# Two transformer layers: cross-attention with convolution, routed experts, masked cross-attention, ternary MLP

A Trainium2 kernel in raw Bass, and a series of changes to it. Each change is traced through the code, then its result is given.

The kernel runs its phases (`setup`, `convolution`, `route`, `experts`, `attention`, `mlp`) as separate `nc.Block()` programs, each with one hand-written queue per engine. The residual stream stays in SBUF as `g.x_all`, 16 batches of 128 rows by 256, and all matmuls and transposes share the eight PSUM banks of `g.bank`. Within a block only counted semaphores order the engines: a producer attaches `then_inc` to its last instruction and a consumer waits for a count computed from the batch and unit index. Attention pipelines the batches in groups of four, with the last group unrolled in Python so that the ternary rounding of the MLP weights fits between its units. The MLP then normalises rows, multiplies by the ternary weights with a squared ReLU between, and adds the scaled result back to `g.x_all`.

## The inputs

The reference program's inputs, by name, type and shape:

~~~text
x: float32 [16, 128, 256]
ctx_2048: float32 [16, 128, 256]
mask_Bx1x2048_fk1: float32 [16, 1, 256]
L0_xattn_ssm_kernel: float32 [16, 256]
L0_xattn_D: float32 [16]
L0_ffn_wa: float32 [256, 16]
L0_ffn_rg: float32 [16, 256, 128]
L0_ffn_rgb: float32 [16, 128]
L0_ffn_rw1: float32 [16, 256, 128]
L0_ffn_rb1: float32 [16, 128]
L0_ffn_rw2: float32 [16, 128, 256]
L0_ffn_rb2: float32 [16, 256]
L0_ffn_sg: float32 [2, 256, 128]
L0_ffn_sgb: float32 [2, 128]
L0_ffn_sw1: float32 [2, 256, 128]
L0_ffn_sb1: float32 [2, 128]
L0_ffn_sw2: float32 [2, 128, 256]
L0_ffn_sb2: float32 [2, 256]
L1_xattn_Wq: float32 [128, 128]
L1_xattn_bq: float32 [128]
L1_xattn_Wk: float32 [128, 128]
L1_xattn_bk: float32 [128]
L1_xattn_Wv: float32 [128, 128]
L1_xattn_bv: float32 [128]
L1_ffn_W_fc: float32 [1024, 256]
L1_ffn_W_proj: float32 [256, 1024]
~~~

## The kernel

This version passes the check below. Parts that the changes do not touch are left out, as marked.

~~~python
from contextlib import ExitStack
import concourse.bass as bass
from concourse import mybir
F32 = mybir.dt.float32
BF16 = mybir.dt.bfloat16
U32 = mybir.dt.uint32
ALU = mybir.AluOpType
ACT = mybir.ActivationFunctionType
AX_X = mybir.AxisListType.X
P = 128
B = 16
L = 256
H = 16
HD = 8
E = 16
SH = 2
F = 128
HID = 1024
KB = L // P
HB = HID // P
GROUP = 64
EPS = 1e-5
NEG = 1e6
DMA = 16
NBUF = 4
PAIRS = H // 2
HR = 64
SLOTS_Q = (0, 1, 2, 0, 1, 0)
SLOTS_K = (0, 0, 0, 1, 1, 2)
NSLOT = len(SLOTS_Q)
TW = L + P
VR = 168
VB = VR - HD
PM = 4
class Shared:
    pass
def build(nc, a, out):
    with ExitStack() as top:
        def sb(ctx, name, shape, dt=F32):
            return ctx.enter_context(nc.sbuf_tensor(name, shape, dt))
        def sem(name):
            return top.enter_context(nc.semaphore(name))
        g = Shared()
        g.bank = top.enter_context(nc.psum_tensor("bank", [P, 8, 512], F32))
# ... lines 45 to 55 left out
        with ExitStack() as att:
            c = AttentionSetup(nc, sb, sem, g, a, att)
            with ExitStack() as ph:
                NE = E + SH
# ... lines 60 to 92 left out
def row_root(nc, act, g, stats_ok, root_ok):
    act.wait_ge(stats_ok, 2 * B)
    nc.scalar.activation(g.rstd[:, :, :], g.mv[:, :, 1:2], ACT.Sqrt, bias=g.epsc[:, :]).then_inc(root_ok, 1)
def row_rstd(nc, dve, g, root_ok, rstd_ok):
    dve.wait_ge(root_ok, 1)
    nc.vector.reciprocal(g.rstd[:, :, :], g.rstd[:, :, :]).then_inc(rstd_ok, 1)
    dve.wait_ge(rstd_ok, 1)
def past(b, n):
    return not isinstance(b, int) or b >= n
def setup(nc, sb, sem, g, a):
    kpad_dram = nc.dram_tensor("kpad_dram", (H, 512), F32, kind="Internal").ap()
# ... lines 104 to 114 left out
            def _(sp):
                sp.wait_ge(kpad_zero, 1)
                sp.dma_start(kpad[:, P - 1:P - 1 + L], a["L0_xattn_ssm_kernel"]).then_inc(ker_in, DMA)
                sp.dma_start(dcol[:, :], a["L0_xattn_D"].rearrange("(h o) -> h o", o=1)).then_inc(ker_in, DMA)
                for n in range(4):
                    sp.dma_start(g.x_all[:, 4 * n:4 * n + 4, :],
                                 a["x"][4 * n:4 * n + 4].rearrange("b p l -> p b l")).then_inc(x_in, DMA)
                sp.wait_ge(kpad_ok, 1)
                sp.dma_start(kpad_dram, kpad[:, :]).then_inc(kpad_out, DMA)
                sp.wait_ge(kpad_out, DMA)
                hankel = bass.AP(kpad_dram.tensor, 0, [[1, P], [512, H], [1, L]])
                sp.dma_start(hank[:, :, :], hankel).then_inc(hank_in, DMA)
                sp.wait_ge(x_in, 4 * DMA)
            @block.gpsimd
            def _(pool):
                nc.gpsimd.memset(kpad[:, :], 0.0).then_inc(kpad_zero, 1)
                nc.gpsimd.memset(g.ident[:, :], 0.0)
                nc.gpsimd.memset(flip[:, :], 0.0).then_inc(eye_zero, 1)
                pool.wait_ge(eye_zero, 1)
                nc.gpsimd.affine_select(out=g.ident[:, :], in_=g.ident[:, :], compare_op=ALU.not_equal, fill=1.0,
                                        base=0, pattern=[[-1, P]], channel_multiplier=1)
                nc.gpsimd.affine_select(out=flip[:, :], in_=flip[:, :], compare_op=ALU.not_equal, fill=1.0,
                                        base=-(P - 1), pattern=[[1, P]], channel_multiplier=1).then_inc(eye_ok, 1)
            @block.vector
            def _(dve):
                nc.vector.memset(g.epsc[:, :], EPS)
                dve.wait_ge(ker_in, 2 * DMA)
                nc.vector.tensor_tensor(kpad[:, P - 1:P], kpad[:, P - 1:P], dcol[:, :], ALU.add).then_inc(kpad_ok, 1)
                for n in range(H // 2):
                    dve.wait_ge(flipped, n + 1)
                    ps = g.bank[:, n, :].rearrange("p (h l) -> p h l", h=2)
                    nc.vector.tensor_copy(g.tmat[:, 2 * n:2 * n + 2, 0:L], ps)
                    nc.vector.tensor_copy(g.tmat[:, 2 * n:2 * n + 2, L:TW], ps[:, :, 0:P])
            @block.tensor
            def _(pe):
                pe.wait_ge(eye_ok, 1)
                pe.wait_ge(hank_in, DMA)
                for n in range(H // 2):
                    nc.tensor.matmul(g.bank[:, n, :], flip[:, :],
                                     hank[:, 2 * n:2 * n + 2, :].rearrange("p h l -> p (h l)"),
                                     start=True, stop=True).then_inc(flipped, 1)
# ... lines 156 to 167 left out
RUNS = ((0, 3), (3, 2), (5, 1))
N_STACK = 2 * len(RUNS)
def convolution(nc, sb, sem, g, a):
    ctx_dram = a["ctx_2048"].rearrange("b p l -> p b l")
    q_dram = nc.dram_tensor("a_q_dram", (2, 2, 3, HD, PAIRS, 2 * L), BF16, kind="Internal").ap()
    k_dram = nc.dram_tensor("a_k_dram", (2, 2, 3, HD, PAIRS, 2 * L), BF16, kind="Internal").ap()
    with ExitStack() as ph:
# ... lines 175 to 192 left out
        NU = PAIRS
        NQ = NU // 2
        STEPS = B // 2
        with nc.Block() as block:
            @block.sync
            def _(sp):
                def place(i, w):
                    j = 2 * i + w
                    sp.wait_ge(zeroed, 2)
                    sp.wait_ge(parts_ok, j + 1)
                    spill(sp, qpart[:, w], q_dram[w], spilled[w])
                    spill(sp, kpart[:, w], k_dram[w], spilled[2 + w])
                    sp.wait_ge(spilled[w], 6 * DMA * (i + 1))
                    stack(sp, q_dram[w], lambda e: qs[:, w], SLOTS_Q, stacked[w], 2 * L)
                    sp.wait_ge(spilled[2 + w], 6 * DMA * (i + 1))
                    stack(sp, k_dram[w], lambda e: kz[:, w, e], SLOTS_K, stacked[w], 2 * L)
                place(0, 0)
                place(0, 1)
                with sp.Fori(1, STEPS // 2) as i:
                    place(i, 0)
                    place(i, 1)
            @block.gpsimd
            def _(pool):
                def load(i, w):
                    j = 2 * i + w
                    if past(j, 2):
                        pool.wait_ge(turned, j - 1)
                        pool.wait_ge(parts_ok, j - 1)
                    pool.dma_start(ctx_sb[:, w, :].rearrange("p (b l) -> p b l", b=2),
                                   ctx_dram[:, bass.ds(2 * j, 2), :]).then_inc(ctx_in[w], DMA)
                def split(i, w):
                    j = 2 * i + w
                    pool.wait_ge(high_ok, 2 * (j + 1))
                    nc.gpsimd.tensor_tensor(rest[:, w, 0, :], xn[:, w, :], qpart[:, w, 0, :], ALU.subtract).then_inc(rest_ok, 1)
                    nc.gpsimd.tensor_tensor(rest[:, w, 1, :], ctx_sb[:, w, :], kpart[:, w, 0, :], ALU.subtract).then_inc(rest_ok, 1)
                    pool.wait_ge(mid_ok, 2 * (j + 1))
                    if past(j, 2):
                        pool.wait_ge(scored, 2 * NU * (j - 1))
                    nc.gpsimd.tensor_tensor(qpart[:, w, 2, :], rest[:, w, 0, :], qpart[:, w, 1, :], ALU.subtract)
                    nc.gpsimd.tensor_tensor(kpart[:, w, 2, :], rest[:, w, 1, :], kpart[:, w, 1, :], ALU.subtract).then_inc(parts_ok, 1)
# ... lines 233 to 249 left out
            def _(act):
                row_root(nc, act, g, stats_ok, root_ok)
                def prep(i, w):
                    j = 2 * i + w
                    act.wait_ge(xn_ok, 2 * (j + 1))
                    act.wait_ge(ctx_in[w], DMA * (i + 1))
                    if past(j, 2):
# ... lines 257 to 263 left out
                    act.wait_ge(zeroed, 2)
                    act.wait_ge(turned, j + 1)
                    if past(j, 2):
                        act.wait_ge(gathered, 2 * NQ * (j - 1))
# ... lines 268 to 281 left out
            def _(dve):
                row_stats(nc, dve, g, stats_ok)
                row_rstd(nc, dve, g, root_ok, rstd_ok)
                def norm(i, w):
# ... lines 286 to 288 left out
                    for v in range(2):
                        b = 2 * j + v
                        nc.vector.tensor_scalar(xn[:, w, L * v:L * v + L], g.x_all[:, b, :], g.mv[:, b, 0:1],
                                                g.rstd[:, b, :], ALU.subtract, ALU.mult).then_inc(xn_ok, 1)
                def masks(i, w, v):
                    b = 2 * (2 * i + w) + v
# ... lines 295 to 318 left out
            def _(pe):
                def turn(i, w):
                    j = 2 * i + w
                    pe.wait_ge(ctx_in[w], DMA * (i + 1))
                    if past(j, 1):
                        pe.wait_ge(vz_ok, j)
                    for n in range(2 * KB):
                        t = nc.tensor.transpose(g.bank[:, 7, P * n:P * n + P], ctx_sb[:, w, P * n:P * n + P], g.ident[:, :])
                    t.then_inc(turned, 1)
                def scores(i, w, v, n):
                    b = 2 * (2 * i + w) + v
                    if n == 0 and v == 0:
                        pe.wait_ge(stacked[w], 2 * N_STACK * DMA * (i + 1))
                    if past(b, 1) or n >= 3:
                        pe.wait_ge(masked, NU * b + (n - 2 if n >= 3 else 0))
                    s, pair = 2 * (n % 3), UNIT_PAIR[n]
                    for e in range(2):
# ... lines 336 to 378 left out
UNIT_PAIR = tuple(r + 4 * j for r in range(4) for j in range(2))
class AttentionSetup:
    def __init__(self, nc, sb, sem, g, a, ph):
# ... lines 382 to 392 left out
        self.aug_dram = nc.dram_tensor("c_aug_dram", (B, 2, AUG, L), BF16, kind="Internal").ap()
# ... lines 394 to 399 left out
    def mask_scratch(self, sb, ph):
        self.mwork = sb(ph, "c_mwork", [B, 2, L])
        self.aug = sb(ph, "c_aug", [B, 2, AUG, L], BF16)
    def load(self, sp):
        a = self.a
        sp.dma_start(self.mrow[:, :], a["mask_Bx1x2048_fk1"].rearrange("b o l -> b (o l)")).then_inc(self.mrow_in, DMA)
        for n, w in enumerate("qkv"):
            sp.dma_start(self.w_in[:, n, :], a["L1_xattn_W" + w]).then_inc(self.weights_in, DMA)
        for n, w in enumerate("qk"):
            sp.dma_start(self.bias[:, n:n + 1], a["L1_xattn_b" + w].rearrange("(c o) -> c o", o=1)).then_inc(self.weights_in, DMA)
        sp.dma_start(self.bv[:, :], a["L1_xattn_bv"].rearrange("(o c) -> o c", o=1)).then_inc(self.weights_in, DMA)
    def turn(self, pe):
        nc, g = self.nc, self.g
        pe.wait_ge(self.weights_in, 6 * DMA)
        for n in range(3):
            nc.tensor.transpose(g.bank[:, 4, P * n:P * n + P], self.w_in[:, n, :], g.ident[:, :])
        pe.wait_ge(self.mrow_in, DMA)
        for k in range(KB):
            t = nc.tensor.transpose(g.bank[:, 5, B * k:B * k + B], self.mrow[:, P * k:P * k + P], g.ident[0:B, 0:B])
        t.then_inc(self.w_turned, 1)
    def keep(self, act):
        nc, g = self.nc, self.g
        act.wait_ge(self.w_turned, 1)
        nc.scalar.mul(self.wt[:, 0, :], g.bank[:, 4, 0:P], SCALE)
        nc.scalar.copy(self.wt[:, 1:3, :], g.bank[:, 4, P:3 * P].rearrange("p (n c) -> p n c", n=2))
        nc.scalar.copy(self.mask_col[:, :, :], g.bank[:, 5, 0:KB * B].rearrange("p (k b) -> p k b", k=KB)).then_inc(self.w_ok, 1)
        act.wait_ge(self.weights_in, 6 * DMA)
        nc.scalar.mul(self.bias[:, 0:1], self.bias[:, 0:1], SCALE).then_inc(self.w_ok, 1)
    def clear(self, pool):
        nc, g = self.nc, self.g
        nc.gpsimd.memset(self.one_row[:, :], 1.0).then_inc(self.const_ok, 1)
        nc.gpsimd.memset(self.ones[:, :, :], 0.0).then_inc(self.const_ok, 1)
        pool.wait_ge(self.const_ok, 2)
        for r in range(4):
            nc.gpsimd.memset(self.ones[:, r, HD * r:HD * r + HD], 1.0).then_inc(self.const_ok, 1)
        nc.gpsimd.tensor_copy(self.identb[:, :], g.ident[:, :]).then_inc(self.const_ok, 1)
        nc.gpsimd.memset(self.kz[:, :, :, :, :].rearrange("p n e a l -> p (n e a l)").bitcast(U32), 0).then_inc(self.zeroed, 1)
        nc.gpsimd.memset(self.vz[:, :, :, :].rearrange("p n k v -> p (n k v)").bitcast(U32), 0).then_inc(self.zeroed, 1)
# ... lines 438 to 464 left out
SCALE = 1.0 / float(HD) ** 0.5
AUG = 3 + NSLOT
def route(nc, sb, sem, g, a, c):
    xnt = g.xnt
    with ExitStack() as ph:
# ... lines 470 to 488 left out
        with nc.Block() as block:
            @block.sync
            def _(sp):
                sp.dma_start(wa[:, :, :], a["L0_ffn_wa"].rearrange("(k p) e -> p k e", p=P)).then_inc(wa_in, DMA)
                c.load(sp)
                for n in range(4):
                    es = slice(4 * n, 4 * n + 4)
                    sp.dma_start(g.wg[:, es], a["L0_ffn_rg"][es].rearrange("e (k p) f -> p e k f", p=P)).then_inc(g.w_in, DMA)
                    sp.dma_start(g.w1[:, es], a["L0_ffn_rw1"][es].rearrange("e (k p) f -> p e k f", p=P)).then_inc(g.w_in, DMA)
                    sp.dma_start(g.w2[:, es], a["L0_ffn_rw2"][es].rearrange("e p d -> p e d")).then_inc(g.w_in, DMA)
                sp.dma_start(g.wg[:, E:E + SH], a["L0_ffn_sg"].rearrange("e (k p) f -> p e k f", p=P)).then_inc(g.w_in, DMA)
                sp.dma_start(g.w1[:, E:E + SH], a["L0_ffn_sw1"].rearrange("e (k p) f -> p e k f", p=P)).then_inc(g.w_in, DMA)
                sp.dma_start(g.w2[:, E:E + SH], a["L0_ffn_sw2"].rearrange("e p d -> p e d")).then_inc(g.w_in, DMA)
                sp.dma_start(g.b2[CT:CT + E, :], a["L0_ffn_rb2"]).then_inc(g.w_in, DMA)
                sp.dma_start(g.b2[CT + E:CT + E + SH, :], a["L0_ffn_sb2"]).then_inc(g.w_in, DMA)
                for n, (r, s) in enumerate((("L0_ffn_rgb", "L0_ffn_sgb"), ("L0_ffn_rb1", "L0_ffn_sb1"))):
                    sp.dma_start(g.brow[0:E, n, :], a[r]).then_inc(g.b_in, DMA)
                    sp.dma_start(g.brow[E:E + SH, n, :], a[s]).then_inc(g.b_in, DMA)
            @block.gpsimd
            def _(pool):
                nc.gpsimd.iota(count[:, :], pattern=[[1, E]], base=0, channel_multiplier=0).then_inc(const_ok, 1)
                nc.gpsimd.memset(cw[:, :, :], 0.0).then_inc(const_ok, 1)
                def residual(i, u):
                    b = 2 * i + u
                    pool.wait_ge(xn_ok, b + 1)
                    nc.gpsimd.tensor_tensor(g.x_all[:, b, :], g.x_all[:, b, :], xn[:, u, :], ALU.add).then_inc(added, 1)
                with pool.Fori(0, B // 2) as i:
                    residual(i, 0)
                    residual(i, 1)
            @block.scalar
            def _(act):
                c.keep(act)
                row_root(nc, act, g, stats_ok, root_ok)
                def copies(i, u):
                    b = 2 * i + u
                    act.wait_ge(turned, b + 1)
                    if past(b, 2):
                        act.wait_ge(logged, b - 1)
                    ps = g.bank[:, u, 0:L].rearrange("p (k t) -> p k t", k=KB)
                    nc.scalar.copy(xt[:, u, :, :], ps)
                    nc.scalar.copy(xnt[:, :, bass.ds(b * P, P)], ps).then_inc(xt_ok, 1)
                copies(0, 0)
                copies(0, 1)
                with act.Fori(1, B // 2) as i:
                    copies(i, 0)
                    copies(i, 1)
                act.wait_ge(lg_ok, B)
                nc.scalar.activation(prob[:, :, :], best[:, :, 0:2], ACT.Sigmoid).then_inc(prob_ok, 1)
                for n in range(4):
                    act.wait_ge(cw_turned, n + 1)
                    nc.scalar.copy(g.cparts[0:CT, 512 * n:512 * n + 512], g.bank[0:CT, 4 + n, :])
                    nc.scalar.copy(g.cfull[CT:P, 512 * n:512 * n + 512], g.bank[CT:P, 4 + n, :])
                act.wait_ge(cw_turned, 6)
                nc.scalar.copy(g.bcol[:, 0, :], g.bank[:, 0, 0:E + SH])
                nc.scalar.copy(g.bcol[:, 1, :], g.bank[:, 1, 0:E + SH])
            @block.vector
            def _(dve):
                row_stats(nc, dve, g, stats_ok)
                row_rstd(nc, dve, g, root_ok, rstd_ok)
                def norm(i, u):
                    b = 2 * i + u
                    if past(b, 2):
                        dve.wait_ge(turned, b - 1)
                        dve.wait_ge(added, b - 1)
                    nc.vector.tensor_scalar(xn[:, u, :], g.x_all[:, b, :], g.mv[:, b, 0:1], g.rstd[:, b, :],
                                            ALU.subtract, ALU.mult).then_inc(xn_ok, 1)
                def top(i, u):
                    b = 2 * i + u
                    dve.wait_ge(logged, b + 1)
                    nc.vector.tensor_copy(lg[:, b, :], g.bank[:, 2 + u, 0:E]).then_inc(chain, 1)
                def turns(i, last=False):
                    norm(i, 1)
                    top(i, 0)
                    if not last:
                        norm(i + 1, 0)
                    top(i, 1)
# ... lines 565 to 576 left out
                def then(ins):
                    steps[0] += 1
                    ins.then_inc(chain, 1)
                    dve.wait_ge(chain, steps[0])
                dve.wait_ge(const_ok, 2)
                dve.wait_ge(lg_ok, 2 * B)
                then(nc.vector.tensor_copy(atf[:, :, :], at[:, :, 0:2]))
# ... lines 584 to 606 left out
            def _(pe):
                def turn(i, u):
                    b = 2 * i + u
                    pe.wait_ge(xn_ok, b + 1)
                    if past(b, 2):
                        pe.wait_ge(xt_ok, b - 1)
                    for k in range(KB):
                        t = nc.tensor.transpose(g.bank[:, u, P * k:P * k + P], xn[:, u, P * k:P * k + P], g.ident[:, :])
                    t.then_inc(turned, 1)
                def logits(i, u):
                    b = 2 * i + u
                    pe.wait_ge(xt_ok, b + 1)
                    if past(b, 2):
                        pe.wait_ge(chain, b - 1)
                    for k in range(KB):
                        mm = nc.tensor.matmul(g.bank[:, 2 + u, 0:E], xt[:, u, k, :], wa[:, k, :], start=(k == 0), stop=(k == KB - 1))
                    mm.then_inc(logged, 1)
                def turns(i, last=False):
                    turn(i, 1)
                    logits(i, 0)
                    if not last:
                        turn(i + 1, 0)
                    logits(i, 1)
                c.turn(pe)
                pe.wait_ge(wa_in, DMA)
                turn(0, 0)
                turns(0)
                with pe.Fori(1, B // 2 - 1) as i:
                    turns(i)
                turns(B // 2 - 1, last=True)
                pe.wait_ge(chain, B + CHAIN)
                pe.wait_ge(c.w_ok, 1)
                for n in range(4):
                    for m in range(4):
                        t = nc.tensor.transpose(g.bank[:, 4 + n, P * m:P * m + P], cw[:, 4 * n + m, :], g.ident[:, :])
                    t.then_inc(cw_turned, 1)
                pe.wait_ge(g.b_in, 4 * DMA)
                for n in range(2):
                    t = nc.tensor.transpose(g.bank[:, n, 0:E + SH], g.brow[0:E + SH, n, :], g.ident[0:E + SH, 0:E + SH])
                    t.then_inc(cw_turned, 1)
CT = 96
CHAIN = 16
def experts(nc, sb, sem, g, a, c):
    TG = 4
    NT = TG * P
    NE = E + SH
    with ExitStack() as ph:
# ... lines 654 to 660 left out
        RING, YR = 2, 3
        with nc.Block() as block:
            @block.sync
            def _(sp):
                c.send(sp)
            @block.gpsimd
            def _(pool):
                c.mask(pool)
                c.clear(pool)
                pool.wait_ge(c.const_ok, 7)
                pool.wait_ge(c.zeroed, 2)
                with pool.Fori(0, B // TG) as i:
                    pool.wait_ge(summed, i + 1)
                    nc.gpsimd.tensor_copy(cstat[CT:P, :], g.cfull[CT:P, bass.ds(i * NT, NT)]).then_inc(held, 1)
            @block.scalar
            def _(act):
                act.sem_inc(gl_ok, RING)
                with act.Fori(0, B // TG) as i:
                    for e in range(NE):
                        n = NE * i + e
                        act.wait_ge(gated, n + 1)
                        act.wait_ge(hid_ok, n + 1)
                        nc.scalar.activation(gl[:, e % RING, :], g.bank[:, e % 2, :], ACT.Gelu,
                                             bias=g.bcol[:, 0, e:e + 1]).then_inc(gl_ok, 1)
            @block.vector
            def _(dve):
# ... lines 687 to 689 left out
                def hidden(i, e):
# ... lines 691 to 693 left out
                    if e >= E:
                        dve.wait_ge(used, n + 1)
                    dst = hid[:, e % 2, :] if e < E else y[:, e % YR, :]
                    ins = nc.vector.scalar_tensor_tensor(out=dst, in0=g.bank[:, 2 + e % 2, :], scalar=g.bcol[:, 1, e:e + 1],
                                                         in1=gl[:, e % RING, :], op0=ALU.add, op1=ALU.mult)
                    ins.then_inc(hid_ok, 1)
                def weigh(i, e):
                    n = NE * i + e
                    dve.wait_ge(hid_ok, n + 1 + RING)
                    dve.wait_ge(spread, E * i + e + 1)
                    dve.wait_ge(used, n + 1)
                    nc.vector.tensor_tensor(y[:, e % YR, :], hid[:, e % 2, :], g.bank[:, 4 + e % 2, :], ALU.mult).then_inc(y_ok, 1)
                with dve.Fori(0, B // TG) as i:
# ... lines 707 to 721 left out
            def _(pe):
# ... lines 723 to 741 left out
                def second(i, e):
# ... lines 743 to 749 left out
                    for t in range(TG):
                        mm = nc.tensor.matmul(g.bank[:, 6 + t // 2, L * (t % 2):L * (t % 2) + L], y[:, e % YR, P * t:P * t + P],
                                              g.w2[:, e, :], start=(e == 0 and t % 2 == 0), stop=False, skip_group_check=True)
                    mm.then_inc(used, 1)
                with pe.Fori(0, B // TG) as i:
                    first(i, 0)
# ... lines 756 to 764 left out
N_WEIGHTS = 4 * 3 + 3 + 2
def attention(nc, sb, sem, g, a, c, ternary):
    NU, NQ = PAIRS, PAIRS // 2
    AT = HD * NSLOT
    S0, X0, V0 = 16, 2, 2
    ctx_dram = a["ctx_2048"]
    q_dram = nc.dram_tensor("c_q_dram", (4, 2, 3, HD, PAIRS, L), BF16, kind="Internal").ap()
    k_dram = nc.dram_tensor("c_k_dram", (4, 2, 3, HD, PAIRS, L), BF16, kind="Internal").ap()
    kz, vz, ones, mask_all, mask_col, wt, bias, bv, one_row, identb = (
        c.kz, c.vz, c.ones, c.mask_all, c.mask_col, c.wt, c.bias, c.bv, c.one_row, c.identb)
    max_dram = nc.dram_tensor("c_max_dram", (2, 3, 2, PAIRS, L), BF16, kind="Internal").ap()
    with ExitStack() as ph:
# ... lines 777 to 801 left out
        def after(i, u, d):
            return i + (u + d) // 4, (u + d) % 4
        def run(eng, before, body):
            before()
            with eng.Fori(0, B // 4 - 1) as i:
                for u in range(4):
                    body(i, u)
            for u in range(4):
                body(B // 4 - 1, u)
        def ahead(i, u, d):
            return not isinstance(i, int) or 4 * i + u + d < B
        with nc.Block() as block:
# ... lines 814 to 851 left out
            def _(pool):
                def load(i, u):
                    pool.dma_start(ctx_sb[:, u, :], ctx_dram[4 * i + u]).then_inc(ctx_in[u], DMA)
                def split(i, u):
# ... lines 856 to 869 left out
                        pool.wait_ge(c.zeroed, 2)
                        pool.wait_ge(cleared, 1)
                    for e in range(2):
                        for t, rows in enumerate((qs[:, u], kz[:, u, e])):
                            tab = c.aug_dram[b, t]
                            src = bass.AP(tab.tensor, tab.offset, [[L, AUG], [0, PAIRS], [1, L]])
                            pool.dma_start(rows[HR * e + AT:HR * e + AT + AUG], src).then_inc(aug_in[u], DMA)
                def finish(i, u):
                    b = 4 * i + u
                    pool.wait_ge(taken, b + 2)
                    nc.gpsimd.tensor_tensor(o[:, u % 2, :], o[:, u % 2, :], mask_all[:, b, :], ALU.mult).then_inc(o_ok, 1)
                    pool.wait_ge(o_ok, b + 1)
                    nc.gpsimd.tensor_tensor(g.x_all[:, b, :], g.x_all[:, b, :], o[:, u % 2, :], ALU.add).then_inc(added, 1)
                def before():
                    pool.sem_inc(added, 2)
                    nc.gpsimd.memset(qs[:, :, :, :].rearrange("p n a l -> p (n a l)").bitcast(U32), 0).then_inc(cleared, 1)
                    pool.wait_ge(c.mask_in, DMA)
                    for u in range(4):
                        split(0, u)
                def body(i, u):
                    if ahead(i, u, 4):
                        pool.wait_ge(v_done, 4 * i + u + 1)
                        load(*after(i, u, 4))
                        split(*after(i, u, 4))
                    if isinstance(i, int) and u < 2:
                        ternary.round(pool, u)
                    finish(i, u)
                run(pool, before, body)
            @block.scalar
            def _(act):
                def high(i, u):
                    b = 4 * i + u
                    act.wait_ge(qk_ok, 2 * (b + 1))
                    if past(b, 2):
                        for t in range(2):
                            act.wait_ge(spilled[t][u % 2], 6 * DMA * (2 * i + u // 2))
                    for t in range(2):
                        nc.scalar.copy(part[:, u % 2, t, 0, :], qk[:, u % 2, t, :]).then_inc(high_ok, 1)
                def middle(i, u):
                    act.wait_ge(rest_ok, 2 * (4 * i + u + 1))
                    for t in range(2):
                        nc.scalar.copy(part[:, u % 2, t, 1, :], rest[:, u % 2, t, :]).then_inc(mid_ok, 1)
# ... lines 912 to 920 left out
                def maxima(i, u):
                    b = 4 * i + u
                    act.wait_ge(turned, b + 1)
                    nc.scalar.copy(nm[:, u, :], g.bank[0:3 * H, 7, 0:P].bitcast(BF16)).then_inc(nm_ok, 1)
                def probabilities(i, u, n):
                    b = 4 * i + u
                    act.wait_ge(scored, NU * b + n + 1 + S0)
                    act.wait_ge(gathered, NQ * b + n // 2 - 1 + V0)
                    s = 2 * (n % 2)
                    nc.scalar.activation(probs[:, n % PM, :, :], g.bank[:, s:s + 2, :], ACT.Exp).then_inc(probed, 1)
# ... lines 931 to 935 left out
                        high(0, u)
                        middle(0, u)
                        spread(0, u)
                    maxima(0, 0)
                    high(0, 3)
                    middle(0, 3)
                def body(i, u):
                    probabilities(i, u, 0)
                    probabilities(i, u, 1)
                    if ahead(i, u, 3):
                        spread(*after(i, u, 3))
                    probabilities(i, u, 2)
                    if ahead(i, u, 1):
                        maxima(*after(i, u, 1))
                    probabilities(i, u, 3)
                    if isinstance(i, int) and u in (1, 2):
                        (ternary.magnitude if u == 1 else ternary.signs)(act, 0)
                    probabilities(i, u, 4)
                    probabilities(i, u, 5)
                    if ahead(i, u, 4):
                        high(*after(i, u, 4))
                    probabilities(i, u, 6)
                    if ahead(i, u, 4):
                        middle(*after(i, u, 4))
                    if isinstance(i, int) and u in (1, 2):
                        (ternary.magnitude if u == 1 else ternary.signs)(act, 1)
                    probabilities(i, u, 7)
                    if not ahead(i, u, 1):
                        for n in range(HB):
                            ternary.keep(act, n)
                run(act, before, body)
            @block.vector
            def _(dve):
                def norm(i, u):
                    b = 4 * i + u
                    if past(b, 2):
                        dve.wait_ge(proj, b - 1)
                    nc.vector.tensor_scalar(xn[:, u % 2, :], g.x_all[:, b, :], g.mv[:, b, 0:1], g.rstd[:, b, :],
                                            ALU.subtract, ALU.mult).then_inc(xn_ok, 1)
                def project(i, u):
                    b = 4 * i + u
# ... lines 977 to 1014 left out
                def before():
# ... lines 1016 to 1021 left out
                    norm(0, 1)
                    dve.wait_ge(c.w_ok, 2)
                    dve.wait_ge(c.mask_in, DMA)
                    project(0, 0)
# ... lines 1026 to 1056 left out
            def _(pe):
                def project(i, u):
                    b = 4 * i + u
                    pe.wait_ge(xn_ok, b + 1)
                    if past(b, 4):
                        pe.wait_ge(ctx_in[u], DMA * i)
# ... lines 1063 to 1079 left out
                def maxima(i, u, n, two=False):
                    b = 4 * i + u
                    if n == 0:
                        pe.wait_ge(stacked[u], 2 * N_STACK * DMA * (i + 1))
                        pe.wait_ge(aug_in[u], 4 * DMA * (i + 1))
                    if past(b, 1) or n > two:
                        pe.wait_ge(reduced, NU * b + n - two)
                    s = 2 if two and n % 2 else 4
                    for e in range(2):
                        for k in range(KB):
                            mm = nc.tensor.matmul(g.bank[:, s + e, L * k:L * k + L], qs[:, u, n, P * k:P * k + P], kz[:, u, e, n, :],
                                                  start=True, stop=True)
                    mm.then_inc(maxed, 1)
                def turn(i, u, last):
                    b = 4 * i + u
                    pe.wait_ge(chain, 4 * (b + 1) + 1)
                    pe.wait_ge(vz_ok, last)
                    for k in range(KB):
                        t = nc.tensor.transpose(g.bank[:, 7, 64 * k:64 * k + 64].bitcast(BF16),
                                                mpt[:, k, :, :].rearrange("p n h -> p (n h)"), identb[:, :])
                    t.then_inc(turned, 1)
                def scores(i, u, n):
                    b = 4 * i + u
# ... lines 1103 to 1126 left out
                def before():
                    pe.sem_inc(gathered, V0)
                    pe.wait_ge(c.w_ok, 2)
                    pe.wait_ge(c.const_ok, 7)
                    for u in range(3):
                        project(0, u)
# ... lines 1133 to 1174 left out
class Ternary:
    N = HB * L
    NG = N // GROUP
    def __init__(self, nc, sb, sem, g, a, ph):
# ... lines 1179 to 1186 left out
        self.w_in, self.rounded, self.mag_ok, self.signed, self.chain, self.turned, self.copied = (sem("t_" + n) for n in
            ("w_in", "rounded", "mag_ok", "signed", "chain", "turned", "copied"))
    def load(self, sp):
        w = self.w
        sp.dma_start(w[:, 0, :].rearrange("p (n d) -> p n d", d=L), self.a["L1_ffn_W_fc"].rearrange("(n p) d -> p n d", p=P)).then_inc(self.w_in, DMA)
        sp.dma_start(w[:, 1, :].rearrange("p (n h) -> p n h", h=HID), self.a["L1_ffn_W_proj"].rearrange("(n p) h -> p n h", p=P)).then_inc(self.w_in, DMA)
    def round(self, pool, m):
        pool.wait_ge(self.w_in, 2 * DMA)
        self.nc.gpsimd.tensor_copy(self.wb[:, m, :], self.w[:, m, :]).then_inc(self.rounded, 1)
    def magnitude(self, act, m):
        act.wait_ge(self.rounded, m + 1)
        self.nc.scalar.activation(self.mag[:, m, :], self.wb[:, m, :], ACT.Abs).then_inc(self.mag_ok, 1)
    def signs(self, act, m):
        act.wait_ge(self.rounded, m + 1)
        self.nc.scalar.activation(self.sign[:, m, :], self.wb[:, m, :], ACT.Sign).then_inc(self.signed, 1)
    def weigh(self, dve, m):
# ... lines 1203 to 1221 left out
        then(nc.vector.tensor_tensor(mag, mag, self.sign[:, m, :], ALU.mult))
    def turn(self, pe, n, identb):
        pe.wait_ge(self.chain, 14)
        if n >= 2:
            pe.wait_ge(self.copied, n - 1)
        for j in range(4):
            at = L * n + P * j if j < 2 else HID * (j - 2) + P * n
            t = self.nc.tensor.transpose(self.g.bank[:, 4 + n % 2, 64 * j:64 * j + 64].bitcast(BF16),
                                         self.mag[:, j // 2, at:at + P], identb[:, :])
        t.then_inc(self.turned, 1)
    def keep(self, act, n):
        nc, g = self.nc, self.g
        act.wait_ge(self.turned, n + 1)
        ps = g.bank[:, 4 + n % 2, 0:2 * P].bitcast(BF16).rearrange("p (j c) -> p j c", c=P)
        nc.scalar.copy(g.fc[:, :, P * n:P * n + P], ps[:, 0:2, :])
        nc.scalar.copy(g.proj[:, n, :], ps[:, 2:4, :].rearrange("p j c -> p (j c)")).then_inc(self.copied, 1)
def mlp(nc, sb, sem, g, a, out):
    TG = 4
    NT = TG * P
    with ExitStack() as ph:
        xn = sb(ph, "f_xn", [P, TG, L])
        xnt = sb(ph, "f_xnt", [P, KB, NT])
        r = sb(ph, "f_r", [P, 2, NT])
        h = sb(ph, "f_h", [P, 3, NT])
        h2 = sb(ph, "f_h2", [P, 2, NT])
        one = sb(ph, "f_one", [P, 1])
        epsf = sb(ph, "f_epsf", [P, 1])
        rms = sb(ph, "f_rms", [P, 2, TG])
        names = ("root_ok", "rstd_ok", "xn_ok", "turned", "xnt_ok", "fc_ok", "relu_ok", "sq_ok", "h2_ok", "used",
                 "rms_ok", "inv_ok", "outed", "const_ok", "stored")
        (root_ok, rstd_ok, xn_ok, turned, xnt_ok, fc_ok, relu_ok, sq_ok, h2_ok, used, rms_ok, inv_ok, outed, const_ok,
         stored) = (sem("f_" + n) for n in names)
        R, HR3 = 2, 3
        with nc.Block() as block:
            @block.sync
            def _(sp):
                for n in range(B // TG):
                    sp.wait_ge(outed, TG * (n + 2))
                    sp.dma_start(out[TG * n:TG * n + TG].rearrange("b p l -> p b l"), g.x_all[:, TG * n:TG * n + TG, :]).then_inc(stored, DMA)
                sp.wait_ge(stored, B // TG * DMA)
            @block.gpsimd
            def _(pool):
                nc.gpsimd.memset(one[:, :], 1.0).then_inc(const_ok, 1)
                nc.gpsimd.memset(epsf[:, :], 2.0 ** -23).then_inc(const_ok, 1)
                with pool.Fori(0, B // TG) as i:
                    for e in range(HB):
                        n = HB * i + e
                        pool.wait_ge(sq_ok, n + 1 + R)
                        pool.wait_ge(used, n + 2)
                        nc.gpsimd.tensor_tensor(h2[:, e % 2, :], h[:, e % HR3, :], h[:, e % HR3, :], ALU.mult).then_inc(h2_ok, 1)
            @block.scalar
            def _(act):
                row_root(nc, act, g, g.stats_d, root_ok)
                act.sem_inc(relu_ok, R)
                act.wait_ge(const_ok, 2)
                with act.Fori(0, B // TG) as i:
                    act.wait_ge(turned, i + 2)
                    act.wait_ge(fc_ok, HB * i + 1)
                    for k in range(KB):
                        cp = nc.scalar.copy(xnt[:, k, :], g.bank[:, 5 + k, :])
                    cp.then_inc(xnt_ok, 1)
                    for e in range(HB):
                        n = HB * i + e
                        act.wait_ge(fc_ok, n + 2)
                        act.wait_ge(sq_ok, n + 1)
                        nc.scalar.activation(r[:, e % 2, :], g.bank[:, e % 2, :], ACT.Relu).then_inc(relu_ok, 1)
                    act.wait_ge(used, HB * (i + 1) + HR3)
                    nc.scalar.activation(rms[:, 0, :], g.bank[:, 4, 0:TG], ACT.Sqrt, scale=1.0 / HID, bias=epsf[:, :]).then_inc(rms_ok, 1)
            @block.vector
            def _(dve):
                row_means(nc, dve, g, g.stats_d)
                row_rstd(nc, dve, g, root_ok, rstd_ok)
                dve.sem_inc(sq_ok, R)
                dve.sem_inc(outed, TG)
                with dve.Fori(0, B // TG) as i:
                    for u in range(TG):
                        b = TG * i + u
                        dve.wait_ge(turned, i + 1)
                        nc.vector.tensor_scalar(xn[:, u, :], g.x_all[:, b, :], g.mv[:, b, 0:1], g.rstd[:, b, :],
                                                ALU.subtract, ALU.mult).then_inc(xn_ok, 1)
                    for e in range(HB):
                        n = HB * i + e
                        dve.wait_ge(relu_ok, n + 1 + R)
                        dve.wait_ge(used, n + 1)
                        nc.vector.tensor_tensor(h[:, e % HR3, :], r[:, e % 2, :], r[:, e % 2, :], ALU.mult).then_inc(sq_ok, 1)
                    dve.wait_ge(rms_ok, i + 1)
                    nc.vector.reciprocal(rms[:, 1, :], rms[:, 0, :]).then_inc(inv_ok, 1)
                    dve.wait_ge(inv_ok, i + 1)
                    for u in range(TG):
                        b = TG * i + u
                        nc.vector.scalar_tensor_tensor(out=g.x_all[:, b, :], in0=g.bank[:, 2 + u // 2, L * (u % 2):L * (u % 2) + L],
                                                       scalar=rms[:, 1, u:u + 1], in1=g.x_all[:, b, :],
                                                       op0=ALU.mult, op1=ALU.add).then_inc(outed, 1)
            @block.tensor
            def _(pe):
                pe.sem_inc(used, HR3)
                pe.sem_inc(fc_ok, 1)
                pe.sem_inc(turned, 1)
                pe.wait_ge(const_ok, 2)
                def first(i, e):
                    n = HB * i + e
                    pe.wait_ge(relu_ok, n + 1)
                    for k in range(KB):
                        mm = nc.tensor.matmul(g.bank[:, e % 2, :], g.fc[:, k, P * e:P * e + P], xnt[:, k, :], start=(k == 0), stop=(k == KB - 1))
                    mm.then_inc(fc_ok, 1)
                def second(i, e):
                    n = HB * i + e
                    if e == 0:
                        pe.wait_ge(outed, TG * (i + 1))
                    pe.wait_ge(sq_ok, n + 1 + R)
                    for u in range(TG):
                        nc.tensor.matmul(g.bank[:, 2 + u // 2, L * (u % 2):L * (u % 2) + L], h[:, e % HR3, P * u:P * u + P], g.proj[:, e, :],
                                         start=(e == 0 and u % 2 == 0), stop=(e == HB - 1), skip_group_check=True)
                    pe.wait_ge(h2_ok, n + 1)
                    for u in range(TG):
                        mm = nc.tensor.matmul(g.bank[:, 4, u:u + 1], h2[:, e % 2, P * u:P * u + P], one[:, :],
                                              start=(e == 0 and u == 0), stop=(e == HB - 1), skip_group_check=True)
                    mm.then_inc(used, 1)
                with pe.Fori(0, B // TG) as i:
                    pe.wait_ge(xn_ok, TG * (i + 1))
                    for k in range(KB):
                        for u in range(TG):
                            t = nc.tensor.transpose(g.bank[:, 5 + k, P * u:P * u + P], xn[:, u, P * k:P * k + P], g.ident[:, :])
                    t.then_inc(turned, 1)
                    pe.wait_ge(xnt_ok, i + 1)
                    first(i, 0)
                    for e in range(HB):
                        if e + 1 < HB:
                            first(i, e + 1)
                        second(i, e)
_INS = ["x", "ctx_2048", "mask_Bx1x2048_fk1", "L0_xattn_ssm_kernel", "L0_xattn_D", "L0_ffn_wa", "L0_ffn_rg",
# ... lines 1353 to 1355 left out
def kernel(**inputs):
# ... lines 1357 to 1362 left out
    for name in _INS:
        x = _np.ascontiguousarray(inputs[name])
        arrays[f"in_{name}"] = x
        args[name] = nc.dram_tensor(f"in_{name}", x.shape, _mybir.dt.from_np(x.dtype), kind="ExternalInput").ap()
    out = nc.dram_tensor("out_0", (B, P, L), _mybir.dt.float32, kind="ExternalOutput").ap()
# ... lines 1368 to 1371 left out
~~~

## The check

Each version is built for the chip and then run in the instruction-level simulator with its race detector on. The run must end, and the outputs must be finite and agree with the reference within bounds. A version can fail by a data race (a PSUM bank conflict among them), a semaphore race, a deadlock, NaN or inf, wrong values, a read of memory that it has not written, or a refusal by the build. The simulator fills memory that was never written with NaN and refuses most reads of bytes that still belong to an earlier tile.

## Change 1, to the kernel above

~~~diff
--- before.py
+++ after.py
@@ -517,7 +517,6 @@
                     residual(i, 1)
             @block.scalar
             def _(act):
-                c.keep(act)
                 row_root(nc, act, g, stats_ok, root_ok)
                 def copies(i, u):
                     b = 2 * i + u
@@ -532,6 +531,7 @@
                 with act.Fori(1, B // 2) as i:
                     copies(i, 0)
                     copies(i, 1)
+                c.keep(act)
                 act.wait_ge(lg_ok, B)
                 nc.scalar.activation(prob[:, :, :], best[:, :, 0:2], ACT.Sigmoid).then_inc(prob_ok, 1)
                 for n in range(4):
@@ -627,15 +627,14 @@
                     if not last:
                         turn(i + 1, 0)
                     logits(i, 1)
-                c.turn(pe)
                 pe.wait_ge(wa_in, DMA)
                 turn(0, 0)
                 turns(0)
                 with pe.Fori(1, B // 2 - 1) as i:
                     turns(i)
                 turns(B // 2 - 1, last=True)
+                c.turn(pe)
                 pe.wait_ge(chain, B + CHAIN)
-                pe.wait_ge(c.w_ok, 1)
                 for n in range(4):
                     for m in range(4):
                         t = nc.tensor.transpose(g.bank[:, 4 + n, P * m:P * m + P], cw[:, 4 * n + m, :], g.ident[:, :])
~~~

The change moves c.keep and c.turn behind the routing loops of their queues and drops the tensor queue's wait on c.w_ok ahead of the cw transposes. Two things are to be checked: whether the wait for chain at B + CHAIN orders c.keep's reads of banks 4 and 5 before those transposes, and whether the scalar and tensor queues reach w_turned without a circular wait.

`c.keep` reads banks 4 and 5 on the scalar queue, ahead of the `Sigmoid` that raises `prob_ok`. The Trainium skill's PSUM page calls ScalarE's queue strict FIFO, so `prob` follows those reads. The transposes that overwrite banks 4 to 7 read `cw`, the routing weights that `prob` supplies. In the starting kernel `w_ok` reaches 1 ahead of all routing, so the wait for `chain` at 16 + 16 = 32 is what covers the writes of `cw`. Chain at 32 follows `prob`, and `prob` follows keep, so banks 4 and 5 are overwritten only after keep's reads.

The scalar queue's `copies` wait for `turned` up to 16 and `logged` up to 14. The tensor queue's loops wait for `xn_ok` and `xt_ok` up to 16 and `chain` up to 14, and use banks 0 to 3. These waits end without `w_turned`. The tensor queue then reaches `c.turn`, whose six `weights_in` DMAs and one mask DMA the sync queue issued without a wait. `w_turned`, `prob_ok`, `chain` and `cw_turned` then rise in one direction, with no circle.

Verdict: it passes the check.

Result: the version passed the check.

## Change 2, to the kernel above

~~~diff
--- before.py
+++ after.py
@@ -1247,9 +1247,9 @@
         one = sb(ph, "f_one", [P, 1])
         epsf = sb(ph, "f_epsf", [P, 1])
         rms = sb(ph, "f_rms", [P, 2, TG])
-        names = ("root_ok", "rstd_ok", "xn_ok", "turned", "xnt_ok", "fc_ok", "relu_ok", "sq_ok", "h2_ok", "used",
+        names = ("stats_ok", "root_ok", "rstd_ok", "xn_ok", "turned", "xnt_ok", "fc_ok", "relu_ok", "sq_ok", "h2_ok", "used",
                  "rms_ok", "inv_ok", "outed", "const_ok", "stored")
-        (root_ok, rstd_ok, xn_ok, turned, xnt_ok, fc_ok, relu_ok, sq_ok, h2_ok, used, rms_ok, inv_ok, outed, const_ok,
+        (stats_ok, root_ok, rstd_ok, xn_ok, turned, xnt_ok, fc_ok, relu_ok, sq_ok, h2_ok, used, rms_ok, inv_ok, outed, const_ok,
          stored) = (sem("f_" + n) for n in names)
         R, HR3 = 2, 3
         with nc.Block() as block:
@@ -1271,7 +1271,7 @@
                         nc.gpsimd.tensor_tensor(h2[:, e % 2, :], h[:, e % HR3, :], h[:, e % HR3, :], ALU.mult).then_inc(h2_ok, 1)
             @block.scalar
             def _(act):
-                row_root(nc, act, g, g.stats_d, root_ok)
+                row_root(nc, act, g, stats_ok, root_ok)
                 act.sem_inc(relu_ok, R)
                 act.wait_ge(const_ok, 2)
                 with act.Fori(0, B // TG) as i:
@@ -1289,7 +1289,7 @@
                     nc.scalar.activation(rms[:, 0, :], g.bank[:, 4, 0:TG], ACT.Sqrt, scale=1.0 / HID, bias=epsf[:, :]).then_inc(rms_ok, 1)
             @block.vector
             def _(dve):
-                row_means(nc, dve, g, g.stats_d)
+                row_stats(nc, dve, g, stats_ok)
                 row_rstd(nc, dve, g, root_ok, rstd_ok)
                 dve.sem_inc(sq_ok, R)
                 dve.sem_inc(outed, TG)
~~~

In mlp, the change replaces row_means on g.stats_d with row_stats on a new semaphore, stats_ok, which row_root now waits on. Two things are to be checked: whether row_stats fills g.mv for every batch from the final g.x_all and brings stats_ok to 2 * B before row_root reads, and whether the increments and buffers that attention leaves behind for g.stats_d conflict with nothing.

`row_stats(nc, dve, g, stats_ok)` also opens the vector queues of `convolution` and `route`. There `row_root` waits for `2 * B` = 32 on the semaphore passed in and then reads `g.mv[:, :, 1:2]`, and `norm` reads the mean of every batch 0 to 15. A count of 32 therefore means all 16 entries of `g.mv` are filled. The call takes no phase object, only `nc`, `dve`, `g` and the semaphore, and `f_stats_ok` is new, with 16 names unpacked into 16 variables.

Its input `g.x_all` is last written by `finish` in attention's own `nc.Block()`. A block's end joins its queues: `setup` closes its sync queue with `sp.wait_ge(x_in, 4 * DMA)`, and `convolution`, which is not handed `x_in`, reads `g.x_all`. The statistics thus see the final values.

What attention leaves on `g.stats_d` is a count that `row_root` in `mlp` no longer waits for, and an unwaited count holds nothing back. The vector queue rewrites `g.mv` after attention's block has ended; `row_root` reads it behind 32, and the `tensor_scalar` into `xn` behind `root_ok` through `row_rstd`, so both places hold.

Verdict: it passes the check.

Result: the version passed the check.

## Change 3, to the kernel above

~~~diff
--- before.py
+++ after.py
@@ -882,6 +882,8 @@
                     nc.gpsimd.tensor_tensor(g.x_all[:, b, :], g.x_all[:, b, :], o[:, u % 2, :], ALU.add).then_inc(added, 1)
                 def before():
                     pool.sem_inc(added, 2)
+                    for u in range(4):
+                        load(0, u)
                     nc.gpsimd.memset(qs[:, :, :, :].rearrange("p n a l -> p (n a l)").bitcast(U32), 0).then_inc(cleared, 1)
                     pool.wait_ge(c.mask_in, DMA)
                     for u in range(4):
@@ -891,8 +893,6 @@
                         pool.wait_ge(v_done, 4 * i + u + 1)
                         load(*after(i, u, 4))
                         split(*after(i, u, 4))
-                    if isinstance(i, int) and u < 2:
-                        ternary.round(pool, u)
                     finish(i, u)
                 run(pool, before, body)
             @block.scalar
~~~

The change adds four load calls for the first group to the Pool queue's before and removes the calls of ternary.round from its body. Two things are to be checked: whether rounded still reaches the counts that ternary.magnitude and ternary.signs wait for, and whether each wait on ctx_in in project still implies that the load into its own slot of ctx_sb has landed.

`round` raises `rounded` once per call, and the diff deletes the calls for u = 0 and 1. `magnitude(act, 0)`, which waits for `rounded` at 1, would hang in batch 13. That lies in the last group, and other faults come earlier.

In the starting kernel Pool's body calls `load(*after(i, u, 4))`, batches 4 to 15, so each `ctx_in[u]` counts three loads and `pe.wait_ge(ctx_in[u], DMA * i)` asks 16, 32 and 48 for groups 1 to 3. The added load brings 16 with batch u, so group 1's wait no longer implies that batch 4 + u has landed.

Group 0 is outside that count, so its context reaches `ctx_sb`, a tile of attention itself, by another DMA. `load(0, u)` writes the same slot behind `pool.sem_inc(added, 2)` alone, with no wait. The Trainium skill's DMA page leaves only a completion semaphore to order two DMAs. These writes are unordered from the start of the block, a data race on `ctx_sb`. Both carry batch u, so this overlap alone would not harm a chip.

Verdict: it fails with a data race.

Result: the version failed with a data race.

~~~text
RaceCondition: Single-core race (core 0)
WRITE(c_ctx) without proper synchronization with prior op WRITE(c_ctx) that updates c_ctx_first0 to 16, but this WRITE only waited on c_ctx_first0 >= 0. Both are SDMA packets (numbered per (queue, engine) ring, over the whole run, in the order their producers registered them): prior is packets on HWDGE queue of SP (qSPDynamicHW) engines 0,1,2,3,4,5,6,7,8,9,10,11,12,13,14,15 (#231 on engine 0); current is packets on SWDGE queue 0 (qPoolDynamic) engines 0,1,2,3,4,5,6,7,8,9,10,11,12,13,14,15 (#8 on engine 0): different DMA queues, and nothing but a waited semaphore orders packets across queues. R [cut]
[cut]
~~~
